# A change to a kernel

A Trainium2 kernel in Tile for eight cores. Each change is traced through the code before it is run; then its result is given, and at the end why.

## The inputs

From the reference program:

~~~python
kernel_name = 'mk_adaln_d1_jaxref_r8_333ef6'
~~~

The reference program's inputs, by name, type and shape, before any split over the cores:

~~~text
L0_attn_x: bfloat16 [16, 256, 128]
L0_attn_A_log: bfloat16 [64]
L0_attn_WB: bfloat16 [64, 128]
L0_attn_bB: bfloat16 [64]
L0_attn_WC: bfloat16 [64, 128]
L0_attn_bC: bfloat16 [64]
L0_attn_Wd: bfloat16 [1, 128]
L0_attn_bd: bfloat16 [1]
L0_attn_Wo: bfloat16 [128, 64]
L0_attn_bo: bfloat16 [128]
L0_ffn_centroids: bfloat16 [64, 128]
L0_ffn_expert_biases: bfloat16 [64]
L0_ffn_Ws_up: bfloat16 [128, 64]
L0_ffn_Ws_down: bfloat16 [64, 128]
L0_ffn_W_up: bfloat16 [64, 128, 64]
L0_ffn_W_down: bfloat16 [64, 64, 128]
L0_c: bfloat16 [16, 128]
L0_wmod: bfloat16 [128, 768]
~~~

## The kernel

This version passes the check below.

~~~python
import concourse.bass as bass
import concourse.tile as tile
from concourse import mybir
from concourse.masks import make_identity
from concourse.libnrt import PhysicalAddress, get_dma_mask_from_physical, logical_to_physical_core_id
F32 = mybir.dt.float32
BF16 = mybir.dt.bfloat16
ACT = mybir.ActivationFunctionType
ALU = mybir.AluOpType
AX = mybir.AxisListType
EPS_LN = 1e-5
EPS = 1e-6
def input_shard_spec():
    ax = ("core_a", "core_b", "hbm")
    return {"L0_attn_x": (ax, None, None), "L0_c": (ax, None)}
def kernel(tc, ins, outs):
    nc = tc.nc
    V, S, G, T = nc.vector, nc.scalar, nc.gpsimd, nc.tensor
    x = ins["L0_attn_x"]
    out = outs[0]
    ET = mybir.EngineType
    with (
        tc.tile_pool(name="w", bufs=1) as wp,
        tc.tile_pool(name="a", bufs=1) as ap,
        tc.tile_pool(name="dram", bufs=1, space=bass.MemoryType.DRAM) as dp,
        tc.tile_pool(name="pu", bufs=2, space=bass.MemoryType.PSUM) as pu,
        tc.tile_pool(name="px", bufs=1, space=bass.MemoryType.PSUM) as px,
        tc.tile_pool(name="pm", bufs=2, space=bass.MemoryType.PSUM) as pm,
        nc.allow_non_contiguous_dma("small weights"),
        tc.manual_schedule(engines={ET.PE, ET.Activation, ET.DVE, ET.Pool, ET.SP}),
    ):
        def sb(shape, dt, name):
            return wp.tile(shape, dt, name=name)
        def col(name):
            return ins[name].rearrange("(n o) -> n o", o=1)
        x_sb = sb([128, 2, 2, 128], BF16, "x_sb")
        xv = x.rearrange("b (c p j) d -> b p c (j d)", c=2, j=2)
        cT = sb([128, 2], BF16, "cT")
        wmod = sb([128, 768], BF16, "wmod")
        wstk = sb([128, 128], BF16, "wstk")
        wo = sb([128, 64], BF16, "wo")
        eb1 = sb([1, 64], BF16, "eb1")
        wsu = sb([128, 64], BF16, "wsu")
        wsd = sb([64, 128], BF16, "wsd")
        wup = sb([128, 64, 64], BF16, "wup")
        wdn = sb([128, 32, 128], BF16, "wdn")
        wdn_src = ins["L0_ffn_W_down"].rearrange("(q a) f d -> (a f) q d", a=2)
        wup_src = ins["L0_ffn_W_up"].rearrange("e d f -> d e f")
        cWd, cbd, cA, cbB, cbo = (sb([128, 1], BF16, n) for n in ("cWd", "cbd", "cA", "cbB", "cbo"))
        def twice(t):
            return t.rearrange("(b p) ... -> b p ...", b=2)
        for b in range(2):
            (nc.sync if b == 0 else nc.gpsimd).dma_start(out=x_sb[b * 64:(b + 1) * 64].rearrange("p c j d -> p c (j d)"), in_=xv[b])
        nc.scalar.dma_start(out=cT[:], in_=ins["L0_c"].rearrange("b d -> d b"))
        nc.scalar.dma_start(out=wmod[:], in_=ins["L0_wmod"][:, :])
        nc.sync.dma_start(out=wstk[0:64, :], in_=ins["L0_attn_WB"][:, :])
        nc.sync.dma_start(out=wstk[64:128, :], in_=ins["L0_ffn_centroids"][:, :])
        nc.sync.dma_start(out=cWd[:], in_=ins["L0_attn_Wd"].rearrange("o n -> n o"))
        nc.sync.dma_start(out=cbd[:], in_=ins["L0_attn_bd"].rearrange("(o n) -> o n", o=1).to_broadcast([128, 1]))
        for a in range(2):
            nc.sync.dma_start(out=cA[a * 64:(a + 1) * 64, :], in_=col("L0_attn_A_log"))
        nc.sync.dma_start(out=wo[:], in_=ins["L0_attn_Wo"][:, :])
        for a in range(2):
            nc.sync.dma_start(out=cbB[a * 64:(a + 1) * 64, :], in_=col("L0_attn_bB"))
        nc.sync.dma_start(out=cbo[:], in_=col("L0_attn_bo"))
        nc.sync.dma_start(out=eb1[:], in_=ins["L0_ffn_expert_biases"].rearrange("(o n) -> o n", o=1))
        nc.sync.dma_start(out=wsu[:], in_=ins["L0_ffn_Ws_up"][:, :])
        nc.sync.dma_start(out=wsd[:], in_=ins["L0_ffn_Ws_down"][:, :])
        for i in range(4):
            nc.sync.dma_start(out=wup[:, i * 16:(i + 1) * 16, :], in_=wup_src[:, i * 16:(i + 1) * 16, :])
        for i in range(2):
            nc.sync.dma_start(out=wdn[:, i * 16:(i + 1) * 16, :], in_=wdn_src[:, i * 16:(i + 1) * 16, :])
        S.preload_act_table_set("silu_and_others")
        idf = sb([128, 128], F32, "idf")
        make_identity(nc, idf[:])
        junk = sb([128, 512], BF16, "junk")
        V.memset(junk[:], 0.0)
        lneps = sb([128, 1], F32, "lneps")
        V.memset(lneps[:], -13.815510557964274)
        tiny = sb([128, 1], F32, "tiny")
        V.memset(tiny[:], 1e-12)
        mhalf = sb([128, 2], F32, "mhalf")
        V.memset(mhalf[:], -0.5)
        ones64 = sb([64, 64], BF16, "ones64")
        V.memset(ones64[:], 1.0)
        ones1 = sb([1, 128], BF16, "ones1")
        V.memset(ones1[:], 1.0)
        cum = ap.tile([128, 257], F32, name="cum")
        V.memset(cum[:, 0:1], 0.0)
        idb = sb([128, 128], BF16, "idb")
        V.tensor_copy(out=idb[:], in_=idf[:])
        warm_ps = px.tile([128, 512], F32, name="warm_ps", tag="y0")
        def warm(n, cols=512, t=None):
            t = warm_ps if t is None else t
            for _ in range(n):
                T.matmul(t[:, 0:cols], lhsT=junk[:, 0:128], rhs=junk[:, 0:cols], start=True, stop=True)
        warm(9)
        st1 = sb([128, 2, 2, 6], F32, "st1")
        mv1 = sb([128, 2, 2, 2], F32, "mv1")
        r1 = sb([128, 2, 2], F32, "r1")
        def stats(src, st, mv, r, c):
            for j in range(2):
                V.bn_stats(out=st[:, c, j, :], in_=src(j))
            for j in range(2):
                V.bn_aggr(out=mv[:, c, j, :], in_=st[:, c, j, :])
            V.tensor_scalar(out=r[:, c, :], in0=mv[:, c, :, 1], scalar1=EPS_LN, scalar2=None, op0=ALU.add)
            G.tensor_tensor(out=r[:, c, :], in0=r[:, c, :], in1=mhalf[:], op=ALU.pow)
        sc = sb([128, 2], F32, "sc")
        hl = sb([128, 4], BF16, "hl")
        S.activation(sc[:], cT[:], ACT.Silu)
        S.activation(hl[:, 0:2], cT[:], ACT.Silu)
        S.preload_act_table_set("softplus")
        G.tensor_tensor(out=hl[:, 2:4], in0=sc[:], in1=hl[:, 0:2], op=ALU.subtract)
        h1 = [[sb([128, 128], F32, f"h1{c}{j}") for j in range(2)] for c in range(2)]
        h1T = [[sb([128, 64, 2], F32, f"h1T{c}{b}") for b in range(2)] for c in range(2)]
        mod = sb([128, 6, 2], F32, "mod")
        ca1 = sb([128, 2], F32, "ca1")
        mb = [pu.tile([128, 2, 512], F32, name=f"mb{b}", tag="up") for b in range(2)]
        h1T_ps = [[mb[b][:, 0, 0:128].rearrange("p (j t) -> p j t", j=2) for b in range(2)], None]
        wt_ps = px.tile([128, 128], BF16, name="wt_ps", tag="y1")
        mod_ps = pm.tile([128, 6, 2], F32, name="mod_ps", tag="m")
        wbT = sb([128, 64], F32, "wbT")
        cen2 = sb([128, 2, 64], F32, "cen2")
        wdr = sb([128, 64], F32, "wdr")
        def norm1(c):
            for j in range(2):
                V.tensor_scalar(out=h1[c][j][:], in0=x_sb[:, c, j, :], scalar1=mv1[:, c, j, 0:1], scalar2=r1[:, c, j:j + 1],
                                op0=ALU.subtract, op1=ALU.mult)
        def tr1(c):
            if c == 1:
                t = [pm.tile([128, 2, 64], F32, name=f"h1p{b}", tag="m") for b in range(2)]
                h1T_ps[1] = [t[0][:], t[1][:]]
            for b in range(2):
                for j in range(2):
                    T.transpose(h1T_ps[c][b][:, j], h1[c][j][b * 64:(b + 1) * 64, :], idf[b * 64:(b + 1) * 64, b * 64:(b + 1) * 64])
        def evac1(c, b):
            if (c, b) == (1, 0):
                V.tensor_scalar(out=h1T[c][b][:].rearrange("p t j -> p j t"), in0=h1T_ps[c][b],
                                scalar1=ca1[:, b:b + 1], scalar2=mod[:, 0, b:b + 1], op0=ALU.mult, op1=ALU.add)
            else:
                S.activation(h1T[c][b][:].rearrange("p t j -> p j t"), h1T_ps[c][b], ACT.Identity,
                             bias=mod[:, 0, b:b + 1], scale=ca1[:, b:b + 1])
        for c in range(2):
            stats(lambda j: x_sb[:, c, j, :], st1, mv1, r1, c)
        T.transpose(wt_ps[:], wstk[:], idb[:])
        S.copy(out=wbT[:], in_=wt_ps[:, 0:64])
        for i in (1, 0, 2, 3, 4, 5):
            for k in range(2):
                T.matmul(mod_ps[:, i, :], lhsT=wmod[:, i * 128:(i + 1) * 128], rhs=hl[:, 2 * k:2 * k + 2], start=(k == 0), stop=(k == 1))
        S.activation(ca1[:], mod_ps[:, 1, :], ACT.Identity, bias=1.0)
        S.copy(out=mod[:], in_=mod_ps[:])
        norm1(0)
        G.tensor_copy(out=wdr[:], in_=cWd[:].to_broadcast([128, 64]))
        colf = sb([128, 3], F32, "colf")
        G.tensor_copy(out=colf[:, 0:1], in_=cbd[:])
        tr1(0)
        warm(2, 256)
        norm1(1)
        for b in range(2):
            evac1(0, b)
        Ap = sb([128, 1], F32, "Ap")
        S.activation(Ap[:], cA[:], ACT.Softplus)
        tr1(1)
        warm(1, 256)
        for b in range(2):
            evac1(1, b)
        for i in range(2):
            V.tensor_copy(out=cen2[:, i, :], in_=wt_ps[:, 64:128])
        db = pu.tile([128, 2, 512], F32, name="db", tag="up")
        db1 = pu.tile([128, 2, 512], F32, name="db1", tag="up")
        dl_ps, bt_ps = [db[:, 0, 0:128], db1[:, 0, 0:128]], [db[:, 1, 0:128], db1[:, 1, 0:128]]
        dlt = ap.tile([128, 256], F32, name="dlt")
        cs = [slice(c * 128, (c + 1) * 128) for c in range(2)]
        def proj(dst, w, c):
            for b in range(2):
                T.matmul(dst[c][b * 64:(b + 1) * 64, :], lhsT=w[:], rhs=h1T[c][b][:].rearrange("p t j -> p (t j)"),
                         start=True, stop=True)
        proj(dl_ps, wdr, 0)
        warm(1, 256)
        S.activation(dlt[:, cs[0]], dl_ps[0], ACT.Softplus, bias=colf[:, 0:1])
        proj(dl_ps, wdr, 1)
        warm(1, 256)
        S.activation(dlt[:, cs[1]], dl_ps[1], ACT.Softplus, bias=colf[:, 0:1])
        proj(bt_ps, wbT, 1)
        proj(bt_ps, wbT, 0)
        S.preload_act_table_set("exp_and_others")
        A = sb([128, 1], F32, "A")
        Ah = sb([128, 1], F32, "Ah")
        cb1 = sb([128, 2], F32, "cb1")
        G.tensor_scalar(out=cb1[:], in0=mod[:, 4, :], scalar1=1.0, scalar2=None, op0=ALU.add)
        gm = mod[:].rearrange("p (h i) b -> p h i b", h=2)[:, :, 2, :]
        gs = sb([128, 2, 2], F32, "gs")
        G.tensor_scalar(out=gs[:], in0=gm, scalar1=0.0, scalar2=2.0, op0=ALU.is_ge, op1=ALU.mult)
        G.tensor_scalar(out=gs[:], in0=gs[:], scalar1=-1.0, scalar2=None, op0=ALU.add)
        gx = sb([128, 2, 2], F32, "gx")
        G.tensor_tensor(out=gx[:], in0=gs[:], in1=gm, op=ALU.mult)
        G.tensor_scalar(out=gx[:], in0=gx[:], scalar1=0.25, scalar2=None, op0=ALU.max)
        gt = sb([128, 2, 2], F32, "gt")
        G.tensor_tensor(out=gt[:], in0=gs[:], in1=gx[:], op=ALU.mult)
        wos = sb([128, 2, 64], F32, "wos")
        G.tensor_tensor(out=wos[:], in0=wo[:].unsqueeze(1).to_broadcast([128, 2, 64]),
                        in1=gt[:, 0, :].unsqueeze(2).to_broadcast([128, 2, 64]), op=ALU.mult)
        G.tensor_copy(out=colf[:, 2:3], in_=cbo[:])
        gabo = sb([128, 2], F32, "gabo")
        G.tensor_scalar(out=gabo[:], in0=gt[:, 0, :], scalar1=colf[:, 2:3], scalar2=None, op0=ALU.mult)
        G.tensor_copy(out=colf[:, 1:2], in_=cbB[:])
        bcol = sb([128, 2, 2, 64], F32, "bcol")
        G.tensor_copy(out=bcol[:, 0], in_=gabo[:].unsqueeze(2).to_broadcast([128, 2, 64]))
        G.tensor_copy(out=bcol[:, 1], in_=gt[:, 1, :].unsqueeze(2).to_broadcast([128, 2, 64]))
        woT_ps = pm.tile([128, 128], F32, name="woT_ps", tag="m")
        T.transpose(woT_ps[:], wos[:].rearrange("p b n -> p (b n)"), idf[:])
        gb_ps = pm.tile([128, 128], F32, name="gb_ps", tag="m")
        T.matmul(gb_ps[:], lhsT=bcol[:, 1].rearrange("p b t -> p (b t)"), rhs=idf[:], start=True, stop=True)
        def a_t(nm):
            return [ap.tile([128, 128], F32, name=f"{nm}{c}") for c in range(2)]
        th, E_, Ct, C2, t1, t2, rd, z, ss = (a_t(n) for n in ("th", "E_", "Ct", "C2", "t1", "t2", "rd", "z", "ss"))
        Q = [ap.tile([128, 64, 2], F32, name=f"Q{c}") for c in range(2)]
        V.tensor_tensor_scan(out=cum[:, 1:129], data0=dlt[:, cs[0]], data1=dlt[:, cs[0]],
                             initial=0.0, op0=ALU.add, op1=ALU.bypass)
        V.tensor_scalar(out=A[:], in0=Ap[:], scalar1=-1.0, scalar2=None, op0=ALU.mult)
        V.tensor_scalar(out=Ah[:], in0=Ap[:], scalar1=-0.5, scalar2=None, op0=ALU.mult)
        V.tensor_tensor_scan(out=cum[:, 129:257], data0=dlt[:, cs[1]], data1=dlt[:, cs[1]],
                             initial=cum[:, 128:129], op0=ALU.add, op1=ALU.bypass)
        iA = sb([128, 1], F32, "iA")
        V.tensor_scalar(out=iA[:], in0=A[:], scalar1=EPS, scalar2=None, op0=ALU.add)
        V.reciprocal(out=iA[:], in_=iA[:])
        btS = ap.tile([128, 128], F32, name="btS")
        V.tensor_scalar(out=btS[:], in0=bt_ps[1], scalar1=colf[:, 1:2], scalar2=None, op0=ALU.add)
        woT = sb([128, 128], F32, "woT")
        V.tensor_copy(out=woT[:], in_=woT_ps[:])
        x2_ps = [px.tile([128, 2, 128], F32, name=f"x2_ps{c}", tag=f"y{c}") for c in range(2)]
        S.activation(E_[0][:], dlt[:, cs[0]], ACT.Exp, scale=A[:])
        S.activation(th[0][:], dlt[:, cs[0]], ACT.Tanh, scale=Ah[:])
        S.activation(Ct[0][:], cum[:, cs[0]], ACT.Exp, scale=A[:])
        S.activation(E_[1][:], dlt[:, cs[1]], ACT.Exp, scale=A[:])
        S.activation(th[1][:], dlt[:, cs[1]], ACT.Tanh, scale=Ah[:])
        S.activation(Ct[1][:], cum[:, cs[1]], ACT.Exp, scale=A[:])
        S.preload_act_table_set("sigmoid_and_others")
        G.tensor_tensor(out=C2[0][:], in0=Ct[0][:], in1=Ct[0][:], op=ALU.mult)
        G.tensor_scalar(out=t1[1][:], in0=E_[1][:], scalar1=1.0, scalar2=None, op0=ALU.add)
        G.tensor_tensor(out=t1[1][:], in0=t1[1][:], in1=th[1][:], op=ALU.mult)
        G.tensor_scalar(out=t1[1][:], in0=t1[1][:], scalar1=1.0, scalar2=-1.0, op0=ALU.add, op1=ALU.add)
        G.tensor_tensor(out=t2[1][:], in0=t1[1][:], in1=btS[:], op=ALU.mult)
        S.activation(rd[1][:], cum[:, cs[1]], ACT.Sigmoid, scale=Ap[:], bias=lneps[:])
        S.activation(C2[1][:], Ct[1][:], ACT.Square)
        gbB = sb([128, 128], F32, "gbB")
        S.copy(out=gbB[:], in_=gb_ps[:])
        S.preload_act_table_set("silu_and_others")
        for c in range(2):
            T.matmul(x2_ps[c][:], lhsT=idb[:], rhs=x_sb[:, c], start=True, stop=False, skip_group_check=True)
            T.matmul(x2_ps[c][:], lhsT=bcol[:, 0].rearrange("p b t -> p (b t)"), rhs=idf[:].unsqueeze(1).to_broadcast([128, 2, 128]),
                     start=False, stop=False, skip_group_check=True)
        wm0 = pm.tile([128, 512], F32, name="wm0", tag="m")
        def q_mm(c):
            for j in range(2):
                for b in range(2):
                    T.matmul(x2_ps[c][b * 64:(b + 1) * 64, j, :], lhsT=Q[c][b * 64:(b + 1) * 64, :, j], rhs=woT[b * 64:(b + 1) * 64, :],
                             start=False, stop=(j == 1), skip_group_check=True)
        def w_a(c):
            V.scalar_tensor_tensor(out=t1[c][:], in0=E_[c][:], scalar=1.0, in1=th[c][:], op0=ALU.add, op1=ALU.mult)
        def w_b(c):
            V.tensor_scalar(out=t1[c][:], in0=t1[c][:], scalar1=1.0, scalar2=-1.0, op0=ALU.add, op1=ALU.add)
        def w_c(c):
            V.scalar_tensor_tensor(out=t2[c][:], in0=bt_ps[c], scalar=colf[:, 1:2], in1=t1[c][:], op0=ALU.add, op1=ALU.mult)
        def s_b(c):
            V.tensor_tensor_scan(out=ss[c][:], data0=z[c][:], data1=z[c][:],
                                 initial=0.0 if c == 0 else ss[0][:, 127:128], op0=ALU.add, op1=ALU.bypass)
        def s_c(c):
            V.scalar_tensor_tensor(out=Q[c][:].rearrange("p t j -> p (t j)"), in0=ss[c][:], scalar=iA[:], in1=C2[c][:],
                                   op0=ALU.mult, op1=ALU.mult)
        w_a(0)
        w_b(0)
        V.tensor_scalar(out=rd[0][:], in0=Ct[0][:], scalar1=EPS, scalar2=None, op0=ALU.add)
        w_c(0)
        V.reciprocal(out=rd[0][:], in_=rd[0][:])
        V.tensor_mul(out=z[0][:], in0=t2[0][:], in1=rd[0][:])
        s_b(0)
        s_c(0)
        warm(3, t=wm0)
        q_mm(0)
        warm(2, 384, t=wm0)
        V.scalar_tensor_tensor(out=z[1][:], in0=rd[1][:], scalar=1.0 / EPS, in1=t2[1][:], op0=ALU.mult, op1=ALU.mult)
        s_b(1)
        s_c(1)
        q_mm(1)
        sel = sb([32, 16, 128], BF16, "sel")
        G.tensor_copy(out=sel[:].rearrange("e q (a f) -> e (q a) f", a=2), in_=idf[0:32, 0:32].unsqueeze(2).to_broadcast([32, 32, 64]))
        st2 = sb([128, 2, 2, 6], F32, "st2")
        mv2 = sb([128, 2, 2, 2], F32, "mv2")
        r2 = sb([128, 2, 2], F32, "r2")
        x2 = [sb([128, 2, 128], F32, f"x2{c}") for c in range(2)]
        h2 = [[sb([128, 128], F32, f"h2{c}{j}") for j in range(2)] for c in range(2)]
        h2T = [sb([128, 2, 2, 64], F32, f"h2T{c}") for c in range(2)]
        h2Tb = sb([128, 2, 2, 2, 64], BF16, "h2Tb")
        def ln2_a(c):
            stats(lambda j: x2_ps[c][:, j, :], st2, mv2, r2, c)
            S.copy(out=x2[c][:], in_=x2_ps[c][:])
        def ln2_b(c):
            for j in range(2):
                V.tensor_scalar(out=h2[c][j][:], in0=x2[c][:, j, :], scalar1=mv2[:, c, j, 0:1], scalar2=r2[:, c, j:j + 1],
                                op0=ALU.subtract, op1=ALU.mult)
        h2T_ps = [None, None]
        def ln2_t(c):
            if c == 0:
                hb_ = [pu.tile([128, 2, 512], F32, name=f"hb{b}", tag="up") for b in range(2)]
                t = [hb_[b][:, 0, 0:128].rearrange("p (j t) -> p j t", j=2) for b in range(2)]
            else:
                h_ = pm.tile([128, 2, 2, 64], F32, name="h2T_ps", tag="m")
                h2T_ps[c] = [h_[:, :, b] for b in range(2)]
                for j in range(2):
                    T.transpose(h_[:, j].rearrange("p b t -> p (b t)"), h2[c][j][:], idf[:])
                return
            h2T_ps[c] = t
            for b in range(2):
                for j in range(2):
                    T.transpose(t[b][:, j], h2[c][j][b * 64:(b + 1) * 64, :], idf[b * 64:(b + 1) * 64, b * 64:(b + 1) * 64])
        def ln2_e(c, b):
            if (c, b) == (0, 1):
                S.activation(h2T[c][:, :, b, :], h2T_ps[c][b], ACT.Identity, bias=mod[:, 3, b:b + 1], scale=cb1[:, b:b + 1])
            else:
                V.tensor_scalar(out=h2T[c][:, :, b, :], in0=h2T_ps[c][b],
                                scalar1=cb1[:, b:b + 1], scalar2=mod[:, 3, b:b + 1], op0=ALU.mult, op1=ALU.add)
        sg = sb([128, 2, 2, 64], F32, "sg")
        sx = sb([128, 2, 2, 64], F32, "sx")
        rx = sb([128, 2, 2, 64], F32, "rx")
        m8 = sb([128, 2, 2, 8], F32, "m8")
        br = sb([128, 2, 2, 64], F32, "br")
        w_ = sb([128, 2, 2, 64], BF16, "w_")
        ws = sb([128, 2, 2], F32, "ws")
        cwT = sb([64, 2, 256], BF16, "cwT")
        cwd = [dp.tile([64, 256], BF16, name=f"cwd{c}") for c in range(2)]
        cwb = sb([128, 2, 32, 256], BF16, "cwb")
        ebz = sb([1, 2, 64], BF16, "ebz")
        G.memset(ebz[:, 0], 0.0)
        G.tensor_copy(out=ebz[:, 1], in_=eb1[:])
        def aff_b(c):
            af_ps = px.tile([128, 2, 2, 64], F32, name="af_ps", tag=f"y{c}")
            T.matmul(af_ps[:].rearrange("t j h e -> t j (h e)"), lhsT=ones1[:],
                     rhs=ebz[:].rearrange("o h e -> o (h e)").unsqueeze(1).to_broadcast([1, 2, 128]), start=True, stop=False,
                     skip_group_check=True)
            return af_ps
        def aff(c, af_ps):
            for j in range(2):
                T.matmul(af_ps[:, j], lhsT=h2T[c][:, j].rearrange("p b t -> p (b t)"), rhs=cen2[:], start=False, stop=(j == 1),
                         skip_group_check=True)
        def sig_act(c, af_ps):
            S.activation(sx[:, c], af_ps[:, :, 0, :], ACT.Silu, bias=tiny[:])
        def sig_a(c, af_ps):
            V.tensor_scalar(out=rx[:, c], in0=af_ps[:, :, 0, :], scalar1=1e-12, scalar2=None, op0=ALU.add)
        def sig_b(c):
            V.reciprocal(out=rx[:, c], in_=rx[:, c])
        def sig_c(c):
            V.scalar_tensor_tensor(out=sg[:, c], in0=rx[:, c], scalar=3.0e38, in1=sx[:, c], op0=ALU.min, op1=ALU.mult)
        def route_m(c, af_ps):
            for j in range(2):
                V.max(out=m8[:, c, j, :], in_=af_ps[:, j, 1, :])
            for j in range(2):
                V.match_replace(out=br[:, c, j, :], in_to_replace=m8[:, c, j, :], in_values=af_ps[:, j, 1, :], imm_value=-3.0e38)
        def route_a(c):
            V.scalar_tensor_tensor(out=w_[:, c], in0=br[:, c], scalar=-2.0e38, in1=sg[:, c], op0=ALU.is_le, op1=ALU.mult)
        def route_n(c):
            V.tensor_reduce(out=ws[:, c], in_=w_[:, c], axis=AX.X, op=ALU.add)
            V.tensor_scalar(out=ws[:, c], in0=ws[:, c], scalar1=1e-8, scalar2=None, op0=ALU.add)
            V.reciprocal(out=ws[:, c], in_=ws[:, c])
        cps = [None]
        def route_b(c, full=True):
            cwT_ps = pm.tile([64, 2, 128], BF16, name="cwT_ps", tag="m")
            for j in range(2):
                T.transpose(cwT_ps[:, j, :], w_[:, c, j, :], idb[:])
            cps[0] = cwT_ps
            if full:
                route_c(c)
        def route_c(c):
            V.tensor_copy(out=cwT[:, c], in_=cps[0][:].rearrange("e j t -> e (j t)"))
            nc.sync.dma_start(out=cwd[c][:], in_=cwT[:, c])
        def spread1(c, q0, q1, a):
            src = cwd[c][:].rearrange("(o q a) t -> o q a t", a=2, o=1)[:, q0:q1, a, :]
            nc.sync.dma_start(out=cwb[a * 64:(a + 1) * 64, c, q0:q1, :], in_=src.to_broadcast([64, q1 - q0, 256]))
        def spread(c, qs):
            for q0, q1 in zip(qs[:-1], qs[1:]):
                for a in range(2):
                    spread1(c, q0, q1, a)
        wm = pm.tile([128, 512], F32, name="wm", tag="m")
        ln2_a(0)
        warm(3, t=wm)
        ln2_a(1)
        ln2_b(0)
        ln2_t(0)
        ln2_e(0, 0)
        ln2_e(0, 1)
        S.copy(out=h2Tb[:, 0], in_=h2T[0][:])
        warm(1, 256, t=wm)
        af0 = aff_b(0)
        aff(0, af0)
        ln2_b(1)
        mine = sb([128, 2, 2, 128], BF16, "mine")
        ev = [sb([128, 8, 256], BF16, f"ev{c}") for c in range(2)]
        sl = sb([128, 2, 33, 256], BF16, "sl")
        wup2 = wup[:].rearrange("p (q a) f -> p q (a f)", a=2)
        rhs = [h2Tb[:, c].rearrange("p j b t -> p (j b t)") for c in range(2)]
        y_ps = [px.tile([128, 2, 128], F32, name=f"y_ps{c}", tag=f"y{c}") for c in range(2)]
        yj = [[y_ps[0][:, 0], y_ps[0][:, 1]], [y_ps[1][:, 0], None]]
        def up(i):
            c, q0 = i // 8, (i % 8) * 4
            u = pu.tile([128, 4, 256], F32, name="u", tag="up")
            for q in range(4):
                T.matmul(u[:, q, :], lhsT=wup2[:, q0 + q, :], rhs=rhs[c], start=True, stop=True)
            S.activation(sl[:, c, q0:q0 + 4, :], u[:], ACT.Silu)
        def mul(i):
            c, q0 = i // 8, (i % 8) * 4
            V.tensor_mul(out=sl[:, c, q0:q0 + 4, :], in0=sl[:, c, q0:q0 + 4, :], in1=cwb[:, c, q0:q0 + 4, :])
        def down(i, js=((0, 1),)):
            c, q0 = i // 8, (i % 8) * 4
            for jj in js:
                for q in range(q0, q0 + 4):
                    for j in jj:
                        T.matmul(yj[c][j], lhsT=sl[:, c, q, j * 128:(j + 1) * 128], rhs=wdn[:, q, :],
                                 start=(q == 0 and (c == 1 or j == 0)), stop=(q == 31 and (c == 1 or j == 1)), skip_group_check=True)
        def shared_up(c):
            ups = pm.tile([64, 256], F32, name="ups", tag="m")
            T.matmul(ups[:], lhsT=wsu[:], rhs=rhs[c], start=True, stop=True)
            S.activation(sl[0:64, c, 32, :], ups[:], ACT.Silu)
        def shared_mul(c):
            s_ps = pm.tile([64, 256], F32, name="s_ps", tag="m")
            T.matmul(s_ps[:], lhsT=ones64[:], rhs=cwT[:, c], start=True, stop=True)
            V.scalar_tensor_tensor(out=sl[0:64, c, 32, :], in0=s_ps[:], scalar=1e-8, in1=sl[0:64, c, 32, :], op0=ALU.add, op1=ALU.mult)
        def shared_down(c):
            for j in range(2):
                T.matmul(yj[c][j], lhsT=sl[0:64, c, 32, j * 128:(j + 1) * 128], rhs=wsd[:], start=False, stop=False,
                         skip_group_check=True)
        grB = sb([128, 2, 2, 128], F32, "grB")
        def prep(c):
            for j in range(2):
                G.tensor_scalar(out=grB[:, c, j], in0=gbB[:], scalar1=ws[:, c, j:j + 1], scalar2=None, op0=ALU.mult)
        def finish(c, js=(0, 1)):
            for j in js:
                yg = ap.tile([128, 128], F32, name=f"yg{c}{j}")
                V.tensor_tensor(out=yg[:], in0=yj[c][j], in1=grB[:, c, j], op=ALU.mult)
                V.tensor_add(out=mine[:, c, j], in0=yg[:], in1=x2[c][:, j])
        NB = 2
        def bc(i, hs=(0, 1)):
            for h in hs:
                b_ps = pm.tile([128, 2, 256], F32, name="b_ps", tag="m")
                q0 = i * 4 + h * 2
                for q in range(2):
                    T.matmul(b_ps[:, q, :], lhsT=sel[:, q0 + q, :], rhs=cwT[0:32, 0], start=True, stop=True)
                V.tensor_mul(out=sl[:, 0, q0:q0 + 2, :], in0=sl[:, 0, q0:q0 + 2, :], in1=b_ps[:])
        route_m(0, af0)
        sig_a(0, af0)
        up(0)
        ln2_t(1)
        sig_act(0, af0)
        af1 = aff_b(1)
        for b in range(2):
            ln2_e(1, b)
        G.tensor_copy(out=h2Tb[:, 1], in_=h2T[1][:])
        up(1)
        up(2)
        aff(1, af1)
        sig_b(0)
        sig_c(0)
        route_a(0)
        route_m(1, af1)
        up(3)
        route_b(0)
        sig_a(1, af1)
        for c in range(2):
            G.memset(ev[c][:], 0.0)
        spread(0, (8, 16))
        spread1(0, 16, 24, 0)
        sig_act(1, af1)
        sig_b(1)
        up(4)
        bc(0, (0,))
        sig_c(1)
        bc(0, (1,))
        route_a(1)
        up(5)
        up(6)
        bc(1)
        down(0)
        up(7)
        route_b(1)
        spread1(0, 16, 24, 1)
        spread(0, (24, 32))
        spread(1, (0, 8, 16, 24, 32))
        down(1)
        up(8)
        mul(2)
        shared_up(0)
        shared_up(1)
        mul(3)
        up(9)
        down(2)
        shared_mul(0)
        mul(4)
        down(3)
        mul(5)
        up(10)
        route_n(0)
        prep(0)
        shared_mul(1)
        down(4)
        mul(6)
        shared_down(0)
        up(11)
        down(5)
        mul(7)
        route_n(1)
        prep(1)
        yj[1][1] = pm.tile([128, 128], F32, name="yj11", tag="m")[:]
        for i in range(12, 16):
            up(i)
            mul(i - 4)
            down(i - 6)
            if i == 14:
                shared_down(1)
        finish(0, (0,))
        mul(12)
        down(10)
        mul(13)
        down(11)
        finish(0, (1,))
        mul(14)
        down(12)
        mul(15)
        down(13)
        for j in range(2):
            down(14, ((j,),))
            down(15, ((j,),))
            finish(1, (j,))
        ov = out.rearrange("(r b) (c p j) d -> b c p r (j d)", b=2, c=2, j=2)
        with tc.collective(replica_groups=[list(range(8))], shared_outs=[ev[0][:], ev[1][:]], sems=2) as cc:
            for arm in tc.SwitchCoreId([ET.Pool]):
                rank = arm.logical % 8
                src = arm.pa.phys
                dst = logical_to_physical_core_id(arm.logical - rank, arm.node_id_4, trn_type="TRN2")
                pa = PhysicalAddress.from_phys(dst, node_id=arm.node_id_4)
                legal = get_dma_mask_from_physical(src, dst)
                mask = legal
                total = sum(bin(get_dma_mask_from_physical(logical_to_physical_core_id(arm.logical - rank + r, arm.node_id_4,
                                                                                       trn_type="TRN2"), dst)).count("1")
                            for r in range(8))
                for c in range(2):
                    cc.remote_dma(ev[c][:, rank], mine[:, c].rearrange("p j d -> p (j d)"), remote_sem=cc.sems[c],
                                  pid=pa.pnc, routing_id=pa.rid, dma_engine_mask=mask)
                if rank == 0:
                    for c in range(2):
                        cc.wait_inc(cc.sems[c], total, acquire=[ev[c][:]])
        for c in range(2):
            for b, eng in ((0, nc.sync), (1, nc.scalar)):
                eng.dma_start(out=ov[b, c], in_=ev[c][b * 64:(b + 1) * 64])
~~~

## The check

Each version is built for the chip and then run in the instruction-level simulator with its race detector on. The run must end, and the outputs must be finite and agree with the reference within bounds. A version can fail by a data race, a semaphore race, a deadlock, NaN or inf, wrong values, a read of memory that it has not written, or a refusal by the build. The simulator fills memory that was never written with NaN and refuses most reads of bytes that still belong to an earlier tile. Tile gives a tile its slot at its first write; tiles of one tag take their slots in the order in which the code first writes them, while other ready work may be reordered; a deadlock over slots is found when the kernel is built.

## Change 1, to the kernel above

~~~diff
--- before.py
+++ after.py
@@ -89,6 +89,12 @@
         V.memset(cum[:, 0:1], 0.0)
         idb = sb([128, 128], BF16, "idb")
         V.tensor_copy(out=idb[:], in_=idf[:])
+        zp = [[sb([128, 128], BF16, f"zp{j}{t}") for t in range(2)] for j in range(2)]
+        for j in range(2):
+            for t in range(2):
+                V.memset(zp[j][t][:], 0.0)
+                V.tensor_copy(out=zp[j][t][:].rearrange("q (b h k) -> q b h k", b=2, h=2)[:, :, t],
+                              in_=idb[:].rearrange("q (b h k) -> q b h k", b=2, h=2)[:, :, j])
         warm_ps = px.tile([128, 512], F32, name="warm_ps", tag="y0")
         def warm(n, cols=512, t=None):
             t = warm_ps if t is None else t
@@ -214,7 +220,7 @@
         def a_t(nm):
             return [ap.tile([128, 128], F32, name=f"{nm}{c}") for c in range(2)]
         th, E_, Ct, C2, t1, t2, rd, z, ss = (a_t(n) for n in ("th", "E_", "Ct", "C2", "t1", "t2", "rd", "z", "ss"))
-        Q = [ap.tile([128, 64, 2], F32, name=f"Q{c}") for c in range(2)]
+        Q = a_t("Q")
         V.tensor_tensor_scan(out=cum[:, 1:129], data0=dlt[:, cs[0]], data1=dlt[:, cs[0]],
                              initial=0.0, op0=ALU.add, op1=ALU.bypass)
         V.tensor_scalar(out=A[:], in0=Ap[:], scalar1=-1.0, scalar2=None, op0=ALU.mult)
@@ -227,7 +233,7 @@
         btS = ap.tile([128, 128], F32, name="btS")
         V.tensor_scalar(out=btS[:], in0=bt_ps[1], scalar1=colf[:, 1:2], scalar2=None, op0=ALU.add)
         woT = sb([128, 128], F32, "woT")
-        V.tensor_copy(out=woT[:], in_=woT_ps[:])
+        V.tensor_scalar(out=woT[:], in0=woT_ps[:], scalar1=iA[:], scalar2=None, op0=ALU.mult)
         x2_ps = [px.tile([128, 2, 128], F32, name=f"x2_ps{c}", tag=f"y{c}") for c in range(2)]
         S.activation(E_[0][:], dlt[:, cs[0]], ACT.Exp, scale=A[:])
         S.activation(th[0][:], dlt[:, cs[0]], ACT.Tanh, scale=Ah[:])
@@ -247,14 +253,17 @@
         S.copy(out=gbB[:], in_=gb_ps[:])
         S.preload_act_table_set("silu_and_others")
         for c in range(2):
-            T.matmul(x2_ps[c][:], lhsT=idb[:], rhs=x_sb[:, c], start=True, stop=False, skip_group_check=True)
+            for j in range(2):
+                for t in range(2):
+                    T.matmul(x2_ps[c][:, j], lhsT=zp[j][t][:], rhs=x_sb[:, c, t, :], start=(j == 0 and t == 0), stop=False,
+                             skip_group_check=True)
             T.matmul(x2_ps[c][:], lhsT=bcol[:, 0].rearrange("p b t -> p (b t)"), rhs=idf[:].unsqueeze(1).to_broadcast([128, 2, 128]),
                      start=False, stop=False, skip_group_check=True)
         wm0 = pm.tile([128, 512], F32, name="wm0", tag="m")
         def q_mm(c):
             for j in range(2):
                 for b in range(2):
-                    T.matmul(x2_ps[c][b * 64:(b + 1) * 64, j, :], lhsT=Q[c][b * 64:(b + 1) * 64, :, j], rhs=woT[b * 64:(b + 1) * 64, :],
+                    T.matmul(x2_ps[c][b * 64:(b + 1) * 64, j, :], lhsT=Q[c][b * 64:(b + 1) * 64, j * 64:(j + 1) * 64], rhs=woT[b * 64:(b + 1) * 64, :],
                              start=False, stop=(j == 1), skip_group_check=True)
         def w_a(c):
             V.scalar_tensor_tensor(out=t1[c][:], in0=E_[c][:], scalar=1.0, in1=th[c][:], op0=ALU.add, op1=ALU.mult)
@@ -266,8 +275,9 @@
             V.tensor_tensor_scan(out=ss[c][:], data0=z[c][:], data1=z[c][:],
                                  initial=0.0 if c == 0 else ss[0][:, 127:128], op0=ALU.add, op1=ALU.bypass)
         def s_c(c):
-            V.scalar_tensor_tensor(out=Q[c][:].rearrange("p t j -> p (t j)"), in0=ss[c][:], scalar=iA[:], in1=C2[c][:],
-                                   op0=ALU.mult, op1=ALU.mult)
+            V.tensor_tensor(out=Q[c][:].rearrange("p (j s k) -> p j k s", j=2, s=2),
+                            in0=ss[c][:].rearrange("p (j k s) -> p j k s", j=2, s=2),
+                            in1=C2[c][:].rearrange("p (j k s) -> p j k s", j=2, s=2), op=ALU.mult)
         w_a(0)
         w_b(0)
         V.tensor_scalar(out=rd[0][:], in0=Ct[0][:], scalar1=EPS, scalar2=None, op0=ALU.add)
@@ -394,7 +404,7 @@
         aff(0, af0)
         ln2_b(1)
         mine = sb([128, 2, 2, 128], BF16, "mine")
-        ev = [sb([128, 8, 256], BF16, f"ev{c}") for c in range(2)]
+        ev = [sb([32, 16, 256], BF16, f"ev{i}") for i in range(4)]
         sl = sb([128, 2, 33, 256], BF16, "sl")
         wup2 = wup[:].rearrange("p (q a) f -> p q (a f)", a=2)
         rhs = [h2Tb[:, c].rearrange("p j b t -> p (j b t)") for c in range(2)]
@@ -454,6 +464,8 @@
         for b in range(2):
             ln2_e(1, b)
         G.tensor_copy(out=h2Tb[:, 1], in_=h2T[1][:])
+        for e in ev:
+            G.memset(e[:].rearrange("k r d -> k (r d)").bitcast(F32), 0.0)
         up(1)
         up(2)
         aff(1, af1)
@@ -464,8 +476,6 @@
         up(3)
         route_b(0)
         sig_a(1, af1)
-        for c in range(2):
-            G.memset(ev[c][:], 0.0)
         spread(0, (8, 16))
         spread1(0, 16, 24, 0)
         sig_act(1, af1)
@@ -529,24 +539,25 @@
             down(14, ((j,),))
             down(15, ((j,),))
             finish(1, (j,))
-        ov = out.rearrange("(r b) (c p j) d -> b c p r (j d)", b=2, c=2, j=2)
-        with tc.collective(replica_groups=[list(range(8))], shared_outs=[ev[0][:], ev[1][:]], sems=2) as cc:
+        ov = out.rearrange("r (c j k s) d -> c k r j (s d)", c=2, j=2, s=2)
+        with tc.collective(replica_groups=[list(range(8))], shared_outs=[e[:] for e in ev], sems=4) as cc:
             for arm in tc.SwitchCoreId([ET.Pool]):
                 rank = arm.logical % 8
                 src = arm.pa.phys
                 dst = logical_to_physical_core_id(arm.logical - rank, arm.node_id_4, trn_type="TRN2")
                 pa = PhysicalAddress.from_phys(dst, node_id=arm.node_id_4)
-                legal = get_dma_mask_from_physical(src, dst)
-                mask = legal
-                total = sum(bin(get_dma_mask_from_physical(logical_to_physical_core_id(arm.logical - rank + r, arm.node_id_4,
-                                                                                       trn_type="TRN2"), dst)).count("1")
-                            for r in range(8))
-                for c in range(2):
-                    cc.remote_dma(ev[c][:, rank], mine[:, c].rearrange("p j d -> p (j d)"), remote_sem=cc.sems[c],
-                                  pid=pa.pnc, routing_id=pa.rid, dma_engine_mask=mask)
+                mask = get_dma_mask_from_physical(src, dst)
+                total = 4 * sum(bin(get_dma_mask_from_physical(logical_to_physical_core_id(arm.logical - rank + r, arm.node_id_4,
+                                                                                           trn_type="TRN2"), dst)).count("1")
+                                for r in range(8))
+                for i in range(4):
+                    for b in range(2):
+                        for t in range(2):
+                            ks = slice(b * 64 + t * 32, b * 64 + t * 32 + 32)
+                            cc.remote_dma(ev[i][:, rank * 2 + b, t * 128:(t + 1) * 128], mine[ks, i // 2, i % 2], remote_sem=cc.sems[i],
+                                          pid=pa.pnc, routing_id=pa.rid, dma_engine_mask=mask)
                 if rank == 0:
-                    for c in range(2):
-                        cc.wait_inc(cc.sems[c], total, acquire=[ev[c][:]])
-        for c in range(2):
-            for b, eng in ((0, nc.sync), (1, nc.scalar)):
-                eng.dma_start(out=ov[b, c], in_=ev[c][b * 64:(b + 1) * 64])
+                    for i in range(4):
+                        cc.wait_inc(cc.sems[i], total, acquire=[ev[i][:]])
+        for i in range(4):
+            (nc.sync, nc.scalar)[i % 2].dma_start(out=ov[i // 2][:, :, i % 2], in_=ev[i][:])
~~~

### Trace

1. Hunks in order.
- `zp`: four [128,128] BF16 tiles, made by DVE from `idb`.
- `Q = a_t("Q")`: [128,128] F32 instead of [128,64,2].
- `woT`: the copy out of `woT_ps` becomes a multiply by `iA`.
- `x2_ps[c]` (tags y0, y1): one identity matmul becomes four through `zp`.
- `q_mm`: takes columns `j*64:(j+1)*64`.
- `s_c`: becomes `tensor_tensor` with a permuted output.
- - `ev`: four [32,16,256] BF16 tiles, with their memsets moved up in the code.
- Collective: 4 semaphores, 16 remote DMAs per core, `total` times 4, and a new `ov` for the output.

2. Do the `zp` tiles hold what their readers expect? Each is wholly zeroed by `V.memset(zp[j][t][:], 0.0)`. Then columns (b, h=t, k) receive idb's columns (b, h=j, k). So zp[q, (b,t,k)] = 1 exactly where q = b*64 + j*32 + k. `idb` is written on the line above, and Tile tracks that dependency. Each copy has two free dims, 2 and 32. Every byte is written before the matmul reads it.

3. Does the residual land on the right token? The load `(c p j)` puts token c*128 + 2p + t at x_sb[b*64+p, c, t].
- First trip (j=0, t=0): output partition b*64 + k takes p = k, which is token 2k.
- Middle trip (j=0, t=1): partition b*64 + 32 + k takes token 2k + 1.
- Last trip (j=1, t=1): partition b*64 + 32 + k, column block 1, takes p = 32 + k, which is token 64 + 2k + 1.

The new layout is therefore partition (b,s,k), block j, token c*128 + 64j + 2k + s. For each (j, t), the output rows with h != t receive exact zeros, so the two t passes add up to the full block.

4. Could the start flag lose a partial sum? The tile is 1 KiB per partition, inside one bank. `start=(j == 0 and t == 0)` fires once per c and writes all 128 partitions. The Trainium skill's PSUM page says that such a matmul clears the bits of the whole 2 KiB bank, and that a later matmul without the flag overwrites where bits are clear. So (0,0) overwrites block 0, (0,1) adds to it, (1,0) overwrites block 1 and (1,1) adds. The `bcol` matmul then adds gate*bias, which depends on b only, and b is still partition // 64. The start matmul is the first one issued into the tile, so no second clear comes between.

5. Does Q follow the same layout? `ss` and `C2` are in time order, since `h1T` is written as `p t j`. The write sends time (j,k,s) to column j*64 + s*32 + k. Time 0 goes to column 0, time 1 to 32, time 2 to 1, time 65 to 96, and time 127 to 127. All 128 columns are written once. `q_mm` for j takes columns (s,k) onto partitions b*64 + s*32 + k, which agrees with step 3.

6. Is the new `s_c` legal? The output has free dims [64,2], [1,32], [32,2]; the inputs run contiguously as (j,k,s). The scalar-operands page names the tensor-tensor layout as three 3-D patterns, and the partition count is carried separately, so three free dims fit. Both inputs are SBUF tiles at partition 0, and neither overlaps the output.

7. Is `iA` still applied correctly? Before, it scaled Q's rows, whose partition is (b,n). `woT` has partition (b,n) too, from the transpose of `wos` as `p (b n)`, and `q_mm` contracts over n within b. Moving the factor to the other operand leaves the product unchanged up to rounding. `V.reciprocal(out=iA[:], in_=iA[:])` precedes the new `woT` write. That write has one PSUM tensor, `woT_ps`, and one SBUF scalar, which is allowed.

8. Does anything after x2 assume the old token order? LN2, affinity, routing, experts and `finish` treat each (partition, j) as one token. The gates and `mod` depend only on b. `h2Tb` columns are (j,b,t), and `down` returns them with `j*128:(j+1)*128` to the same partitions. `x2` is read back in the same layout. The permutation carries through to `mine`.

9. Space: `ev` goes from 8192 to 4*8192 = 32768 bytes per partition, and `zp` adds 1024. The large tiles are `sl` 33792, `cwb` 32768, `ev` 32768, `wup` and `wdn` 16384 together, and the `ap` pool about 15 KiB. With the rest, the total is about 163 KiB, below the roughly 208 KiB usable. PSUM tags are unchanged.

10. Are the `ev` tiles fully initialised? Each memset covers 16*256 BF16 = 4096 elements, viewed as 2048 F32, over all 32 partitions. Pool issues them after the `h2Tb` copy; they depend on nothing later, and `prep` follows. Ranks other than 0 thus output zeros. The move drops no wait that another instruction used, and `shared_outs` lists all four tiles.

11. Remote writes: for i, b, t the source is mine[b*64+32t : +32, i//2, i%2], shape [32,128]; the destination ev[i][:, 2*rank+b, t*128:+128] has the same shape. Rank 0, b=0, t=0 writes row 0, columns 0–127. Rank 3, b=1, t=0 writes row 7, columns 0–127. Rank 7, b=1, t=1 writes row 15, columns 128–255. All 32 blocks of an `ev[i]` are disjoint and cover it. `finish` writes each `mine[:, c, j]` before these reads.

12. Does the count match? The old total allowed one DMA per rank and semaphore, each adding its mask's bit count. Now there are b times t = 4 per rank and semaphore, hence `total = 4 * sum(...)`. Could 32 partitions make fewer engines post? The DMA page says that a Pool-issued transfer posts from all engines whatever its shape; how a mask narrows this is not printed, but the sum uses the mask itself. Several DMAs share a semaphore, yet the only wait is for the full sum, so no partial fill can meet it early. At 16 bits per mask at most, the value is 4*8*16 = 512; the Trainium skill does not give a maximum.

13. Output: `r (c j k s) d` gives token c*128 + 64j + 2k + s. `ov[i//2][:, :, i % 2]` is [32,16,256], matching `ev[i]`, with r = 2*rank + b and inner (s d) matching columns t*128 + d. The four stores go to disjoint DRAM bytes, and on rank 0 they follow `acquire=[ev[i][:]]`.

14. No step leaves a fault. The riskiest new access is the set of 32 remote writes per `ev[i]` under one semaphore, closed by `total = 4 * sum(...)` with the acquire. The residual risk lies in the builder's treatment of the 32-partition remote DMAs and of the bitcast memset. The forecast is a pass.

Verdict before the run: it passes the check (chance of passing: 80 in 100).

### Result

The version passed the check.

## Why change 1 passed

A near version read memory that it had not written, or went out of bounds:

~~~text
concourse.bass_interp.WorkerFailure: Worker process crashed during simulation: 2 (exit code 1), 3 (exit code 1), 4 (exit code 1), 5 (exit code 1), 7 (exit code 1), 8 (exit code 1)
Worker 2 raised RuntimeError: Attempt to read data for sbuf tensor ev0_468 (id: 112) accessed memory that's uninitialized
(The other workers' errors are in this exception's `raised`, and on stderr.)
~~~

From that version to this one:

~~~diff
--- before.py
+++ after.py
@@ -465,4 +465,6 @@
             ln2_e(1, b)
         G.tensor_copy(out=h2Tb[:, 1], in_=h2T[1][:])
+        for e in ev:
+            G.memset(e[:].rearrange("k r d -> k (r d)").bitcast(F32), 0.0)
         up(1)
         up(2)
~~~

The likeliest place to break is the final store. Every core runs `(nc.sync, nc.scalar)[i % 2].dma_start(out=ov[i // 2][:, :, i % 2], in_=ev[i][:])`, yet every remote DMA goes to `dst`, the rank 0 core. On the other ranks no DMA fills `ev`; the only write is `G.memset(e[:].rearrange("k r d -> k (r d)").bitcast(F32), 0.0)`. It covers 32 partitions by 2048 F32, all 8192 bytes of each of the four tiles, so those ranks store zeros.

The near version differs by that loop alone. Worker 2 raised a read of `ev0_468` that is "uninitialized", and six workers failed. That fits ranks that receive nothing; the instruction is not named, but the final stores are the only instructions in the code that read `ev`; how worker numbers map to ranks is not printed.

The rule, that a read of unwritten bytes can fail a version, comes from the check and the message. On rank 0 the bytes come from all eight ranks, itself included: 4 blocks per rank, 32 in all, tile each `ev[i]`. There the store waits through `acquire=[ev[i][:]]` for `total = 4 * sum(...)`; the declaration itself holds no engine.

The kernel before the change had the same protection in `G.memset(ev[c][:], 0.0)`, which this version moves and rewrites for the new tiles.

On a chip. No chip run of this version is shown, and a pass in the simulator leaves that open.

The trace in hindsight. The forecast was right. Step 10 decided it: it counted 4096 BF16 as 2048 F32 over 32 partitions and said that the other ranks output zeros. 

Step 14 named the 32 remote writes as the riskiest access, whereas the near run shows the memset to be what the stores of the other ranks depend on.

The result settles, for the build and the simulator, the doubts about the 32-partition remote DMAs, the bitcast memset and the semaphore total in use, whose value is not printed. Step 12 left the effect of the mask unprinted, and step 10 did not ask what orders rank 0's memset before a peer's write; that order rests on the collective's treatment of `shared_outs`, which is not printed.

To carry over. When a gather to one core replaces its destination tiles, check that on every core that still reads them but receives nothing, some local instruction writes the bytes read of each new tile before the read.
